# A change to a kernel

A Trainium2 kernel in raw Bass. Each change is traced through the code before it is run; then its result is given, and at the end why.

## The inputs

From the reference program:

~~~python
kernel_name = 'mk_xattn_ffn_d2_seqx_r4_b1fe95'
~~~

The reference program's inputs, by name, type and shape:

~~~text
x: float32 [4, 512, 256]
ctx_1024: float32 [4, 1024, 256]
mask_BxS2_bk0: bool [4, 1024]
L0_xattn_ln_x_g: float32 [256]
L0_xattn_ln_x_b: float32 [256]
L0_xattn_ln_l_g: float32 [256]
L0_xattn_ln_l_b: float32 [256]
L0_xattn_q_gamma: float32 [64]
L0_xattn_k_gamma: float32 [64]
L0_xattn_W_q: float32 [256, 256]
L0_xattn_W_kv: float32 [256, 512]
L0_xattn_W_out: float32 [256, 256]
L0_xattn_b_out: float32 [256]
L0_ffn_gate_w: float32 [16, 256]
L0_ffn_w_gate: float32 [16, 256, 128]
L0_ffn_w_up: float32 [16, 256, 128]
L0_ffn_w_down: float32 [16, 128, 256]
L0_ffn_ws_gate: float32 [256, 128]
L0_ffn_ws_up: float32 [256, 128]
L0_ffn_ws_down: float32 [128, 256]
L1_ffn_ln1_weight: float32 [256]
L1_ffn_ln1_bias: float32 [256]
L1_ffn_ln2_weight: float32 [256]
L1_ffn_ln2_bias: float32 [256]
L1_ffn_qkv_weight: float32 [384, 256]
L1_ffn_proj_weight: float32 [256, 256]
L1_ffn_router_weight: float32 [16, 256]
L1_ffn_moe_w1: float32 [16, 512, 256]
L1_ffn_moe_w2: float32 [16, 256, 512]
~~~

## The kernel

This version passes the check below. Parts that the changes do not touch are left out, as marked.

~~~python
from contextlib import ExitStack
import numpy as np
import concourse.bass as bass
from concourse import mybir
F32 = mybir.dt.float32
F32R = mybir.dt.float32r
F16 = mybir.dt.float16
I32 = mybir.dt.int32
U32 = mybir.dt.uint32
U8 = mybir.dt.uint8
ALU = mybir.AluOpType
ACT = mybir.ActivationFunctionType
AX = mybir.AxisListType
P = 128
B, S, D = 4, 512, 256
KC = D // P
TB = S // P
NT = B * TB
SC = 1024
CTB = SC // P
H0, DH0 = 4, 64
NPAIR = H0 // 2
KT0 = TB + CTB
NG = B * 3
E = 16
M0 = 128
F1 = 512
FC1 = F1 // P
NSLOT0 = (2 * NT * P + E * (P - 1)) // P
CAP1 = -(-(NT * P * 2 * 5) // (E * 4))
RT1 = -(-CAP1 // P)
NSLOT1 = E * RT1
H1, KV1, DH1 = 16, 4, 16
NRING = 6
NXG = 4
NYG = 4
RSQRT_SEED = float(0x5F3759DF)
BIG = 1e30
COLS = ("ln_x_g0", "ln_x_g1", "ln_x_b0", "ln_x_b1", "ln_l_g0", "ln_l_g1", "ln_l_b0", "ln_l_b1",
# ... lines 40 to 46 stand in the diff
def bc(ap, axis, n):
    a = ap.unsqueeze(axis)
    shape = list(a.shape)
    shape[axis] = n
    return a.broadcast_to(shape)
class BankRing:
    def __init__(self, banks, n, unit_done, evacuated):
        self.banks, self.n, self.unit_done, self.evac = banks, n, unit_done, evacuated
        self.unit = {}
    def take(self, pe, key):
        u = len(self.unit)
        self.unit[key] = u
        if u >= self.n:
            pe.wait_ge(self.evac[u % self.n], u // self.n)
        return self.bank(key)
    def bank(self, key):
        return self.banks[:, self.unit[key] % self.n, :]
    def done(self, key):
        return self.unit[key] + 1
    def evacuated(self, key):
        return self.evac[self.unit[key] % self.n]
    def wait_done(self, eng, key):
        eng.wait_ge(self.unit_done, self.done(key))
    def wait_evacuated(self, eng, key):
        eng.wait_ge(self.evacuated(key), self.unit[key] // self.n + 1)
def build(nc, a, out):
    ctx = ExitStack()
    with ctx:
        def sb(name, shape, dt=F32):
            return ctx.enter_context(nc.sbuf_tensor(name, shape, dt))
        def sem(name):
            return ctx.enter_context(nc.semaphore(name))
# ... lines 79 to 82 left out
        before = sb("before", [P, P], F16)
# ... lines 84 to 129 left out
        def place(at, name, shape, dt=F32):
            size = int(np.prod(shape[1:])) * {F16: 2, U8: 1}.get(dt, 4)
            t = nc.alloc_sbuf_tensor_at(name, shape, dt, offset=at[0])
            at[0] += -(-size // 32) * 32
            assert at[0] <= arena, (name, at[0], arena)
            return t
        at = [-(-base // 64) * 64]
# ... lines 137 to 141 left out
        qkv_w = place(at, "qkv_w", [P, KC, QKV])
# ... lines 143 to 172 left out
        at = [phase_at]
# ... lines 174 to 178 left out
        at = [ctx_at]
# ... lines 180 to 184 left out
        xg2 = place(at, "xg2", [P, NXG, D])
        assert at[0] <= work_at
        at = [work_at]
        un = place(at, "un", [P, B, D])
        uT = place(at, "uT", [P, KC, B * P])
        cprob = place(at, "cprob", [P, 2, SC])
        cprobT = place(at, "cprobT", [P, 2, SC])
        csum = place(at, "csum", [P, 3, 4])
        cmax = place(at, "cmax", [P, 2, 4])
        dn = place(at, "dn", [P, B, D])
        dT = place(at, "dT", [P, KC, B * P])
        hid = place(at, "hid", [P, 2, B, D])
        l_n = place(at, "l_n", [P, B, D])
        lT = place(at, "lT", [P, KC, B * P])
        qkv = place(at, "qkv", [P, B, QKV])
        prod = place(at, "prod", [P, B, D])
        at = [hT_at]
        att_s = place(at, "att_s", [P, B, H1, B])
        att_d = place(at, "att_d", [P, B, H1, B])
# ... lines 204 to 209 stand in the diff
        e_gu = place(at, "e_gu", [P, KC, E, 2 * M0])
        e_dn = place(at, "e_dn", [P, E, D])
        xg = place(at, "xg", [P, NXG, D])
        xgT = place(at, "xgT", [P, 3, D])
        silu = place(at, "silu", [P, 2, M0])
        up = place(at, "up", [P, 2, M0])
        mid = place(at, "mid", [P, 2, M0])
        midT = place(at, "midT", [P, 2, P])
        ysb = place(at, "ysb", [P, 3, D])
        ring_psum = ctx.enter_context(nc.psum_tensor("ring_psum", [P, NRING, 512], F32))
        acc_psum = ctx.enter_context(nc.psum_tensor("acc_psum", [P, 2, 512], F32))
        h_rows = nc.dram_tensor("h_rows", (NT * P, D), F32).ap()
        l_rows = nc.dram_tensor("l_rows", (NT * P, D), F32).ap()
        y2_rows = nc.dram_tensor("y2_rows", (E * CAP1, D), F32).ap()
        y_rows = nc.dram_tensor("y_rows", (NSLOT0 * P, D), F32).ap()
        x_loaded = [sem(f"x_loaded{b}") for b in range(B)]
        ctx_loaded = [sem(f"ctx_loaded{i}") for i in range(2)]
        small_loaded = sem("small_loaded")
        wa_loaded = sem("wa_loaded")
# ... lines 229 to 234 left out
        ln_applied = sem("ln_applied")
# ... lines 236 to 247 left out
        picks_ready = sem("picks_ready")
        rrow_ready = sem("rrow_ready")
        rowhot_ready = sem("rowhot_ready")
        out_stored = sem("out_stored")
        e_loaded = sem("e_loaded")
        shared_mid = sem("shared_mid")
        shared_added = sem("shared_added")
        tilehot_ready = sem("tilehot_ready")
        eslot_ready = sem("eslot_ready")
        slots_ready = sem("slots_ready")
        gathered = [sem(f"gathered{i}") for i in range(NXG)]
        silu_ready = sem("silu_ready")
        y_stored = [sem(f"y_stored{i}") for i in range(3)]
        y_gathered = [sem(f"y_gathered{i}") for i in range(NYG)]
        combined = sem("combined")
        ctx_n_loaded = sem("ctx_n_loaded")
        ctx_t_loaded = sem("ctx_t_loaded")
        wd_loaded = sem("wd_loaded")
        cmax_ready = sem("cmax_ready")
# ... lines 267 to 272 stand in the diff
        rl_diff = sem("rl_diff")
        rl_exp = sem("rl_exp")
        picks2_ready = sem("picks2_ready")
        hots2_ready = sem("hots2_ready")
        slots2_ready = sem("slots2_ready")
        gathered2 = [sem(f"gathered2_{i}") for i in range(NXG)]
        w_loaded = [sem(f"w_loaded{i}") for i in range(NW)]
        y2_stored = [sem(f"y2_stored{i}") for i in range(3)]
        y2_gathered = [sem(f"y2_gathered{i}") for i in range(NYG)]
        finished = sem("finished")
        ring = BankRing(ring_psum, NRING, unit_done, evacuated)
        def col(name):
            i = COLS.index(name)
            return cols[:, i:i + 1]
        def row(name):
            o, n = ROWS[name]
            return rows[:, o:o + n]
        ln_order = [0, 1]
        for b in range(B):
            ln_order.append(3 * b + 2)
            if b + 1 < B:
                ln_order.append(3 * b + 3)
            if b:
                ln_order.append(("h", b - 1))
            if b + 1 < B:
                ln_order.append(3 * b + 4)
        ln_order.append(("h", B - 1))
        ln_order.append(("c", 0))
        for i in range(NSTEP):
            if i % B == 2 and i // B + 1 < TB:
# ... lines 303 to 310 stand in the diff
        def tile_of(n):
            return n % B * TB + n // B
# ... lines 313 to 318 stand in the diff
            def transposes(g):
                pe.wait_ge(ln_applied, ln_at[g] + 1)
                for k in range(KC):
                    bank = ring.take(pe, ("xT", g, k))
                    for t in range(TB):
                        last = pe.transpose(bank[:, t * P:(t + 1) * P], xn[:, g % 2, t, k * P:(k + 1) * P], ident[:, :])
                    last.then_inc(unit_done, 1)
            def projections(g):
                project_keys(g)
                project_rows(g)
            def project_keys(g):
                for k in range(KC):
                    ring.wait_evacuated(pe, ("xT", g, k))
                for p in range(NPAIR):
                    bank = ring.take(pe, ("kT", g, p))
                    for k in range(KC):
                        last = pe.matmul(bank, wkv[:, k, p * P:(p + 1) * P], xnT[:, g % 2, k, :],
                                         start=(k == 0), stop=(k == KC - 1))
                    last.then_inc(unit_done, 1)
# ... lines 338 to 402 left out
            def expert_norm_transposes(b):
                pe.wait_ge(ln_applied, ln_at["h", b] + 1)
# ... lines 405 to 540 left out
            def turn_tokens(key, ln_key, src):
                pe.wait_ge(ln_applied, ln_at[ln_key] + 1)
                for k in range(KC):
                    bank = ring.take(pe, key + (k,))
                    for s in range(B):
                        last = pe.transpose(bank[:, s * P:(s + 1) * P], src[:, s, k * P:(k + 1) * P], ident[:, :])
                    last.then_inc(unit_done, 1)
            def context_scores(n):
# ... lines 549 to 552 left out
                for half in range(2):
                    bank = ring.take(pe, ("cs", n, half))
                    for k in range(KC):
                        last = pe.matmul(bank, uT[:, k, s * P:(s + 1) * P], ctx_t[:, k, s, half * 512:(half + 1) * 512],
                                         start=(k == 0), stop=(k == KC - 1))
                    last.then_inc(unit_done, 1)
            def context_turn(n):
                for half in range(2):
                    ring.wait_evacuated(pe, ("cs", n, half))
                for half in range(2):
                    bank = ring.take(pe, ("cp", n, half))
                    for t in range(4):
                        o = half * 512 + t * P
                        last = pe.transpose(bank[:, t * P:(t + 1) * P], cprob[:, n % 2, o:o + P], ident[:, :])
                    last.then_inc(unit_done, 1)
            def context_values(n):
                for half in range(2):
                    ring.wait_evacuated(pe, ("cp", n, half))
                bank = ring.take(pe, ("co", n))
                for t in range(CTB):
                    last = pe.matmul(bank[:, 0:D], cprobT[:, n % 2, t * P:(t + 1) * P], ctx_n[:, n % B, t, :],
                                     start=(t == 0), stop=(t == CTB - 1))
                last.then_inc(unit_done, 1)
            def project_qkv(c):
                for k in range(KC):
                    ring.wait_evacuated(pe, ("dT", c, k))
                for s in range(B):
                    bank = ring.take(pe, ("qkv", c, s))
                    for k in range(KC):
                        last = pe.matmul(bank[:, 0:QKV], dT[:, k, s * P:(s + 1) * P], qkv_w[:, k, :],
                                         start=(k == 0), stop=(k == KC - 1))
                    last.then_inc(unit_done, 1)
            def turn_attention(c):
                pe.wait_ge(att_done, c + 1)
                for k in range(KC):
                    bank = ring.take(pe, ("oT", c, k))
                    for s in range(B):
                        last = pe.transpose(bank[:, s * P:(s + 1) * P], att_o[:, s, k * P:(k + 1) * P], ident[:, :])
                    last.then_inc(unit_done, 1)
            def project_out(c):
                for k in range(KC):
                    ring.wait_evacuated(pe, ("oT", c, k))
                for i in range(2):
                    bank = ring.take(pe, ("po", c, i))
                    for t in range(2):
                        for k in range(KC):
                            last = pe.matmul(bank[:, t * D:(t + 1) * D], dT[:, k, (2 * i + t) * P:(2 * i + t + 1) * P],
                                             proj_w[:, k, :], start=(k == 0), stop=(k == KC - 1))
                    last.then_inc(unit_done, 1)
            def router2(c):
                for k in range(KC):
                    ring.wait_evacuated(pe, ("lT", c, k))
                bank = ring.take(pe, ("rt", c))
                for s in range(B):
                    for k in range(KC):
                        last = pe.matmul(bank[:, s * E:(s + 1) * E], lT[:, k, s * P:(s + 1) * P], router_w[:, k, :],
                                         start=(k == 0), stop=(k == KC - 1))
                last.then_inc(unit_done, 1)
            turn_tokens(("uT", 0), ("c", 0), un)
            pe.wait_ge(ctx_t_loaded, 16 * KC * B)
            pe.wait_ge(ctx_n_loaded, 16 * 2 * B)
            pe.wait_ge(wd_loaded, 48)
            for i in range(NSTEP):
                if i < NT:
                    context_scores(i)
                if 1 <= i <= NT:
                    context_turn(i - 1)
                if 2 <= i <= NT + 1:
# ... lines 621 to 638 stand in the diff
            pe.matmul(bank[:, 0:NT * E], ones16[:, :], earlier[:, 0:NT, :].rearrange("p t e -> p (t e)"),
                      start=False, stop=True).then_inc(unit_done, 1)
            pe.wait_ge(hots2_ready, 1)
            slot_sources(("source", 1), NSLOT1)
            def expert_turn(e):
                for k in range(KC):
                    bank = ring.take(pe, ("eT", e, k))
                    for r in range(RT1):
                        s, n = e * RT1 + r, min(P, CAP1 - r * P)
                        if k == 0:
                            pe.wait_ge(gathered2[s % NXG], 16 * (s // NXG + 1))
                        last = pe.transpose(bank[:, r * P:r * P + n], xg2[0:n, s % NXG, k * P:(k + 1) * P], ident[0:n, 0:n])
                    last.then_inc(unit_done, 1)
            def expert_up(e):
                for k in range(KC):
                    ring.wait_evacuated(pe, ("eT", e, k))
                pe.wait_ge(w_loaded[e % NW], 32 * (e // NW + 1))
                for f in range(FC1):
                    bank = ring.take(pe, ("h1", e, f))
# ... lines 658 to 678 left out
        def _(sp):
# ... lines 680 to 685 left out
            def load_ctx(c):
                if c >= 2:
                    g = (c - 2) // 2 * 3 + (c - 2) % 2 + 1
                    sp.wait_ge(ln_applied, ln_at[g] + 1)
                sp.dma_start(ctx_in[:, c % 2, :, :],
                             a["ctx"][c // 2, (c % 2) * S:(c % 2 + 1) * S, :].rearrange("(t p) d -> p t d", p=P)).then_inc(ctx_loaded[c % 2], 16)
            def store_normalized(b):
                sp.wait_ge(ln_applied, ln_at["h", b] + 1)
# ... lines 694 to 712 left out
            for s in range(NSLOT0):
# ... lines 714 to 718 left out
                elif s % 2 == 0 and s // 2 < KC * B + 2 * B:
                    b, half = divmod(s // 2 - KC * B, 2)
                    sp.dma_start(ctx_n[:, b, half * 4:half * 4 + 4, :],
                                 a["ctx"][b, half * 512:half * 512 + 512, :].rearrange("(t p) d -> p t d", p=P)).then_inc(ctx_n_loaded, 16)
            def load_expert(e):
                if e == 0:
                    ring.wait_done(sp, ("co", NT - 1))
# ... lines 726 to 729 left out
            for c in range(TB):
# ... lines 731 to 733 left out
                sp.wait_ge(ln_applied, ln_at["l", c] + 1)
                sp.dma_start(l_rows.rearrange("(s c p) d -> p s c d", s=B, c=TB)[:, :, c, :], l_n[:, :, :]).then_inc(l_stored, 16)
# ... lines 736 to 747 left out
        def _(pool):
            count = [0]
            def link(ins):
                count[0] += 1
                ins.then_inc(pool_step, 1)
                pool.wait_ge(pool_step, count[0])
# ... lines 754 to 771 left out
            def add_bias(b):
                pool.wait_ge(ln_applied, ln_at[3 * b] + 1)
                pool.wait_ge(small_loaded, 48)
                xs = x[:, TB * b:TB * b + TB, :]
                pool.tensor_tensor(xs, xs, bc(row("b_out"), 1, TB), ALU.add).then_inc(bias_added, 1)
            def queries_twice(b):
# ... lines 778 to 780 left out
                pool.tensor_tensor(qdup[:, :, 1, :], qn[:, :, :].rearrange("p t (h e) -> p (t h) e", h=H0),
                                   bc(rq[:, :], 2, DH0), ALU.mult).then_inc(qdup_ready, 1)
# ... lines 783 to 801 left out
                pool.tensor_tensor(mid[:, t % 2, :], silu[:, t % 2, :], up[:, t % 2, :], ALU.mult).then_inc(shared_mid, 1)
                if t >= 2:
                    add_shared(pool, t - 2)
            for t in (NT - 2, NT - 1):
                add_shared(pool, t)
            pool.wait_ge(slots_ready, 1)
            pool.wait_ge(hn_stored, 16 * B)
            for s in range(NSLOT0):
                if s >= NXG:
                    ring.wait_done(pool, ("xgT", s - NXG))
                pool.indirect_dma_start(xg[:, s % NXG, :], None, h_rows,
                                        bass.IndirectOffsetOnAxis(ap=source[:, s:s + 1], axis=0)).then_inc(gathered[s % NXG], 16)
            for i in range(3):
                pool.wait_ge(y_stored[i], 16 * len(range(i, NSLOT0, 3)))
            def gather_results(n):
                if n >= NYG:
                    pool.wait_ge(combined, n - NYG + 1)
                for k in range(2):
                    pool.indirect_dma_start(yg[:, n % NYG, k, :], None, y_rows,
# ... lines 821 to 828 stand in the diff
                if s >= NXG:
                    ring.wait_done(pool, ("eT", (s - NXG) // RT1, KC - 1))
                n = min(P, CAP1 - s % RT1 * P)
                pool.indirect_dma_start(xg2[0:n, s % NXG, :], None, l_rows,
                                        bass.IndirectOffsetOnAxis(ap=source[0:n, s:s + 1], axis=0)).then_inc(gathered2[s % NXG], 16)
            for i in range(3):
                pool.wait_ge(y2_stored[i], 16 * len(range(i, NSLOT1, 3)))
            for t in range(NT):
                if t >= NYG:
                    pool.wait_ge(finished, t - NYG + 1)
                else:
                    pool.wait_ge(combined, NT)
                for k in range(2):
                    pool.indirect_dma_start(yg[:, t % NYG, k, :], None, y2_rows,
                                            bass.IndirectOffsetOnAxis(ap=slot_u[:, t, k:k + 1], axis=0)).then_inc(y2_gathered[t % NYG], 16)
        @block.scalar
        def _(act):
            act.dma_start(wkv[:, :, :], a["wkv"]).then_inc(wa_loaded, 16)
            act.dma_start(wq[:, :, :], a["wq"]).then_inc(wa_loaded, 16)
# ... lines 848 to 869 left out
            def copies(key, dst):
                ring.wait_done(act, key)
                act.activation(dst, ring.bank(key), ACT.Copy).then_inc(ring.evacuated(key), 1)
            def copies_part(key, dst, n):
                ring.wait_done(act, key)
                act.activation(dst, ring.bank(key)[:, 0:n], ACT.Copy).then_inc(ring.evacuated(key), 1)
            def values(g):
# ... lines 877 to 879 left out
                for i in range(2):
                    copies(("v", g, i), vals[:, gg * TB + 2 * i:gg * TB + 2 * i + 2, :].rearrange("p t d -> p (t d)"))
            def queries(b):
                if b:
                    act.wait_ge(qdup_ready, 2 * b)
                for i in range(2):
                    copies(("q", 3 * b, i), qn[:, 2 * i:2 * i + 2, :].rearrange("p t d -> p (t d)"))
# ... lines 887 to 905 left out
            def expert_norm_turned(b):
                for k in range(KC):
                    copies(("hT", b, k), hT[:, k, b * S:(b + 1) * S])
# ... lines 909 to 972 left out
                    if s >= 3:
                        act.wait_ge(y_stored[s % 3], 16 * (s // 3))
                    if s == 0:
                        act.wait_ge(shared_added, NT)
                    copies_part(("y", s), ysb[:, s % 3, :], D)
            for k in range(KC):
                copies(("uT", 0, k), uT[:, k, :])
            for i in range(NSTEP):
                if i < NT:
                    if i >= 2:
                        ring.wait_done(act, ("cp", i - 2, 1))
                        if i >= 3:
                            act.wait_ge(x2_done, i - 2)
                    act.wait_ge(cmax_ready, i + 1)
                    for half in range(2):
                        key = ("cs", i, half)
                        act.activation(cprob[:, i % 2, half * 512:(half + 1) * 512], ring.bank(key), ACT.Exp,
                                       bias=cmax[:, i % 2, 3:4], scale=CSCALE,
                                       accum_out=csum[:, i % 3, half:half + 1]).then_inc(ring.evacuated(key), 1)
# ... lines 992 to 1003 stand in the diff
                        if c >= 2:
                            ring.wait_done(act, ("po", c - 2, 1))
                        ring.wait_done(act, key)
                        act.activation(dT[:, k, :], ring.bank(key), ACT.Identity, bias=col(f"ln1_b{k}"),
                                       scale=col(f"ln1_w{k}")).then_inc(ring.evacuated(key), 1)
                if phase == 3 and 0 <= c - 1 < TB:
                    if c >= 2:
                        act.wait_ge(att_done, c - 1)
                    for s in range(B):
# ... lines 1013 to 1029 stand in the diff
            def expert_turned(e):
                key = ("eT", e, 0)
                if e >= 2:
                    ring.wait_done(act, ("h1", e - 2, FC1 - 1))
                copies_part(key, eT[:, e % 2, 0, :], CAP1)
            expert_turned(0)
            for e in range(E):
                for j in range(FC1):
                    key = ("h1", e, j)
                    if e >= 2:
                        ring.wait_done(act, ("h2", e - 2, RT1 - 1))
                    ring.wait_done(act, key)
                    act.activation(h1[:, e % 2, j, :], ring.bank(key)[:, 0:CAP1], ACT.Gelu_apprx_tanh).then_inc(ring.evacuated(key), 1)
                if e + 1 < E:
                    expert_turned(e + 1)
        @block.vector
        def _(dve):
            count = [0]
            turn = [0]
            def link(ins):
                count[0] += 1
                ins.then_inc(dve_step, 1)
                dve.wait_ge(dve_step, count[0])
            def rsqrt(dst, var, n, scale, floor, add):
# ... lines 1054 to 1057 left out
                for i in range(3):
                    link(dve.tensor_tensor(t, y, y, ALU.mult))
                    link(dve.scalar_tensor_tensor(t, t, -0.5, v, ALU.mult, ALU.mult))
                    last = dve.scalar_tensor_tensor(dst if i == 2 else y, t, 1.5, y, ALU.add, ALU.mult)
# ... lines 1062 to 1064 left out
            def normalize(key):
                i = ln_at[key]
                if isinstance(key, tuple) and key[0] == "l":
                    src = hid[:, key[1] % 2, :, :]
# ... lines 1069 to 1099 left out
                if kind == "a":
                    if key >= 2:
                        ring.wait_done(dve, ("xT", key - 2, 1))
                    dst = xn[:, key % 2, :, :]
                elif kind == "h":
                    dst = hn[:, 0, :, :]
# ... lines 1106 to 1108 left out
                else:
                    c = key[1]
                    dst = {"c": un, "d": dn, "l": l_n}[kind]
                    if key == ("c", 0):
                        ring.wait_done(dve, ("y", NSLOT0 - 1))
                    if c:
                        ring.wait_done(dve, ({"c": "uT", "d": "dT", "l": "lT"}[kind], c - 1, KC - 1))
                        if kind == "l":
                            dve.wait_ge(l_stored, 16 * c)
                for t in range(TB):
                    if kind == "l":
                        dve.scalar_tensor_tensor(dst[:, t, :], src[:, t, :], mv[:, i % 4, t, 0:1], row("ln2_w"), ALU.subtract, ALU.mult)
                    else:
                        last = dve.tensor_scalar(dst[:, t, :], src[:, t, :], mv[:, i % 4, t, 0:1], rstd[:, i % 4, t:t + 1],
                                                 ALU.subtract, ALU.mult)
                if kind == "l":
                    turned = dve.tensor_copy(lnt[:, 0, :], lnt[:, 1, :])
                    link(turned)
                    for t in range(TB):
                        last = dve.scalar_tensor_tensor(dst[:, t, :], dst[:, t, :], rstd[:, i % 4, t:t + 1], row("ln2_b"),
                                                        ALU.mult, ALU.add)
                last.then_inc(ln_applied, 1)
# ... lines 1131 to 1153 left out
            def key_norms(g, n):
                b, gg = divmod(g, 3)
                ring.wait_evacuated(dve, ("ss", g + n - 1))
                dst = rkey[:, b % 2, gg * TB:(gg + n) * TB, :].rearrange("p t h -> p (t h)")
                src = kss[:, gg:gg + n, :].rearrange("p g h -> p (g h)")
                rsqrt(dst, src, n * TB * H0, 1.0 / DH0, 1e-16, False).then_inc(rkey_ready, n)
            def query_norms(b):
# ... lines 1161 to 1168 left out
                dve.tensor_tensor(qdup[:, :, 0, :], qn[:, :, :].rearrange("p t (h e) -> p (t h) e", h=H0),
                                  bc(rq[:, :], 2, DH0), ALU.mult).then_inc(qdup_ready, 1)
# ... lines 1171 to 1176 left out
            def add_probs(b, p, j):
# ... lines 1178 to 1186 left out
                dst = psums[:, m % 2, :]
                if j == 0:
                    dve.tensor_copy(dst, src).then_inc(psums_added, 1)
                else:
                    dve.tensor_tensor(dst, dst, src, ALU.add).then_inc(psums_added, 1)
# ... lines 1192 to 1210 left out
            def choose(b):
# ... lines 1212 to 1227 left out
                link(dve.scalar_tensor_tensor(weight[:, ts, :], top8[:, :, 0:2], 2.5, bc(wtmp[:, :, 1], 2, 2), ALU.mult, ALU.mult))
                pick_experts(b)
            def pick_experts(b):
                ts = slice(TB * b, TB * b + TB)
                for k in range(2):
                    last = dve.tensor_tensor(pick[:, k, ts, :], bc(iota[:, 0:E], 1, TB), bc(idxf[:, :, k], 2, E), ALU.is_equal)
# ... lines 1234 to 1240 left out
            def place_choices(b):
# ... lines 1242 to 1245 left out
                for k in range(2):
                    tmp = ptmp[:, k * TB:(k + 1) * TB, :]
                    ins = dve.tensor_tensor(tmp, pick[:, k, ts, :], counted, ALU.mult)
                    if k == 1 and b < B - 1:
                        ins.then_inc(ring.evacuated(key), 1)
                        ring.wait_evacuated(dve, key)
                    else:
                        link(ins)
# ... lines 1254 to 1317 left out
            def one_hots(dst, n, places):
                return dve.tensor_tensor(dst.rearrange("p t k j -> p (t k) j"), bc(iota16[:, 0:n], 1, 2 * NT),
                                         bc(places[:, :, :].rearrange("p t k -> p (t k)"), 2, n), ALU.is_equal)
            def tile_onehots(n):
                hot = tilehot[:, :, :, 0:n]
                link(one_hots(hot, n, rtile16))
                return dve.tensor_tensor(hot.rearrange("p t k j -> p (t k) j"), hot.rearrange("p t k j -> p (t k) j"),
                                         bc(token16[:, :, :].rearrange("p t k -> p (t k)"), 2, n), ALU.mult)
            link(dve.tensor_tensor(ecmp[:, 0:E, :], bc(etiles[:, 0, :], 2, E), bc(thresholds[:, :], 1, E), ALU.is_gt))
# ... lines 1327 to 1329 left out
            for k in range(2):
                link(dve.tensor_tensor(ptmp[:, :, :], pick[:, k, :, :], bc(etiles[:, 0, :], 1, NT), ALU.mult))
                link(dve.tensor_reduce(dest_f[:, :, k], ptmp[:, :, :], AX.X, ALU.add))
            link(dve.tensor_tensor(rtile[:, :, :], rtile[:, :, :], dest_f[:, :, :], ALU.add))
            ins = dve.tensor_scalar(dest_f[:, :, :], rtile[:, :, :], float(P), None, ALU.mult)
            link(ins)
# ... lines 1336 to 1343 left out
            link(dve.tensor_tensor(ecmp[:, 0:NSLOT0, :], bc(etiles[:, 2, :], 1, NSLOT0), bc(iota[:, 0:NSLOT0], 2, E), ALU.is_le))
# ... lines 1345 to 1352 left out
            def copy_out(key, dst, n):
                ring.wait_done(dve, key)
                dve.tensor_copy(dst, ring.bank(key)[:, 0:n]).then_inc(ring.evacuated(key), 1)
            for i in range(NSLOT0 + 3):
                if i < NSLOT0:
                    if i >= 3:
                        ring.wait_done(dve, ("gu", i - 3))
                    copy_out(("xgT", i), xgT[:, i % 3, :], D)
# ... lines 1361 to 1368 left out
                if 2 <= i <= NSLOT0 + 1:
# ... lines 1370 to 1372 left out
                    copy_out(("mT", s), midT[:, s % 2, :], P)
# ... lines 1374 to 1386 left out
            def context_max(n):
                if n >= 2:
                    for half in range(2):
                        ring.wait_evacuated(dve, ("cs", n - 2, half))
                for half in range(2):
                    ring.wait_done(dve, ("cs", n, half))
                    last = dve.tensor_reduce(cmax[:, n % 2, half:half + 1], ring.bank(("cs", n, half)), AX.X, ALU.max)
# ... lines 1394 to 1396 left out
            def add_context(n):
                t, key = tile_of(n), ("co", n)
# ... lines 1399 to 1402 left out
                                         ALU.mult, ALU.add).then_inc(ring.evacuated(key), 1)
                ring.wait_evacuated(dve, key)
                dve.tensor_copy(csum[:, n % 3, 2:3], csum[:, n % 3, 3:4]).then_inc(x2_done, 1)
            def attend_scores(c):
                for s in range(B):
                    ring.wait_evacuated(dve, ("qkv", c, s))
                if c:
                    dve.wait_ge(att_diff, c)
                for k in range(B):
                    n = B - k
                    q = qkv[:, k:B, 0:H1 * DH1].rearrange("p s (g r d) -> p s g r d", g=KV1, d=DH1)
                    key = bc(bc(qkv[:, k, H1 * DH1:(H1 + KV1) * DH1].rearrange("p (g d) -> p g d", d=DH1), 2, H1 // KV1), 1, n)
                    pr = prod[:, 0:n, :].rearrange("p s (g r d) -> p s g r d", g=KV1, d=DH1)
                    for s in range(n):
                        last = dve.tensor_tensor(pr[:, s], q[:, s], key[:, s], ALU.mult)
                    link(last)
                    last = dve.tensor_reduce(att_s[:, k:B, :, k], prod[:, 0:n, :].rearrange("p s (h d) -> p s h d", d=DH1), AX.X, ALU.add)
                    link(last)
                link(dve.tensor_reduce(att_m[:, 0, :, :], att_s[:, :, :, :], AX.X, ALU.max))
# ... lines 1422 to 1458 stand in the diff
                    ring.wait_done(dve, key)
                    xs = hid[:, c % 2, 2 * i:2 * i + 2, :]
                    dve.tensor_tensor(xs, ring.bank(key).rearrange("p (t d) -> p t d", t=2), xs, ALU.add).then_inc(ring.evacuated(key), 1)
                for i in range(2):
                    ring.wait_evacuated(dve, ("po", c, i))
            def router_diff(c):
                key = ("rt", c)
                ring.wait_done(dve, key)
                logits = ring.bank(key)[:, 0:B * E].rearrange("p (s e) -> p s e", e=E)
                link(dve.tensor_reduce(rm[:, 0, :], logits, AX.X, ALU.max))
                dve.tensor_tensor(rl[:, 0, :, :], logits, bc(rm[:, 0, :], 2, E), ALU.subtract).then_inc(ring.evacuated(key), 1)
                ring.wait_evacuated(dve, key)
                dve.tensor_copy(rm[:, 1, :], rm[:, 0, :]).then_inc(rl_diff, 1)
            def choose2(c):
                ts = slice(c, NT, TB)
                dve.wait_ge(rl_exp, c + 1)
                link(dve.tensor_reduce(rm[:, 0, :], rl[:, 1, :, :], AX.X, ALU.add))
                link(dve.reciprocal(rm[:, 1, :], rm[:, 0, :]))
                link(dve.tensor_tensor(score[:, :, :], rl[:, 1, :, :], bc(rm[:, 1, :], 2, E), ALU.mult))
                for s in range(B):
                    last = dve.max(top8[:, s, :], score[:, s, :])
                link(last)
                for s in range(B):
                    last = dve.max_index(idx8[:, s, :], top8[:, s, :], score[:, s, :])
                link(last)
                link(dve.tensor_copy(idxf[:, :, :], idx8[:, :, 0:2]))
                dve.tensor_copy(weight2[:, ts, :], top8[:, :, 0:2])
                for k in range(2):
                    last = dve.tensor_tensor(pick[:, k, ts, :], bc(iota[:, 0:E], 1, B), bc(idxf[:, :, k], 2, E), ALU.is_equal)
                link(last)
                link(dve.tensor_tensor(chosen[:, ts, :], pick[:, 0, ts, :], pick[:, 1, ts, :], ALU.add))
                counts = earlier[:, c + 1:NT + 1:TB, :]
                if c:
                    link(dve.tensor_tensor(counts, earlier[:, c:NT:TB, :], chosen[:, ts, :], ALU.add))
                else:
                    link(dve.tensor_copy(counts, chosen[:, ts, :]))
            for i in range(NSTEP):
# ... lines 1496 to 1507 stand in the diff
                    for n in range(B * (c + 1), B * (c + 2)):
                        combine(n)
                    dve.wait_ge(combined, B * (c + 2))
                    normalize(("c", c + 1))
                if phase == 1 and 0 <= c - 1 < TB:
                    normalize(("d", c - 1))
                    start_hidden(c - 1)
# ... lines 1515 to 1527 stand in the diff
                                        bc(earlier[:, b * TB, :], 1, TB), ALU.add)
                if b < B - 1:
                    link(ins)
            ins.then_inc(picks2_ready, 1)
            for k in range(2):
                link(dve.tensor_tensor(ptmp[:, :, :], pick[:, k, :, :], bc(iota[:, 0:E], 1, NT), ALU.mult))
                link(dve.tensor_reduce(dest_f[:, :, k], ptmp[:, :, :], AX.X, ALU.add))
            key = ("rank2", 0)
            ring.wait_done(dve, key)
            counted = ring.bank(key)[:, 0:NT * E].rearrange("p (t e) -> p t e", e=E)
            for k in range(2):
                link(dve.tensor_tensor(ptmp[:, :, :], pick[:, k, :, :], counted, ALU.mult))
                link(dve.tensor_reduce(rank[:, :, k], ptmp[:, :, :], AX.X, ALU.add))
            dve.tensor_copy(etiles[:, 1, :], ring.bank(key)[:, 0:E]).then_inc(ring.evacuated(key), 1)
            link(dve.tensor_scalar(keep[:, :, :], rank[:, :, :], float(CAP1), None, ALU.is_lt))
            link(dve.tensor_copy(rank_i[:, :, :], rank[:, :, :]))
            link(dve.tensor_scalar(part_i[:, :, :], rank_i[:, :, :], P - 1, None, ALU.bitwise_and))
            link(dve.tensor_copy(rrow16[:, :, :], part_i[:, :, :]))
            link(dve.tensor_scalar(part_i[:, :, :], rank_i[:, :, :], P.bit_length() - 1, None, ALU.arith_shift_right))
# ... lines 1547 to 1559 left out
            def expert_turned(e):
                if e >= 2:
                    ring.wait_done(dve, ("h1", e - 2, FC1 - 1))
                copy_out(("eT", e, 1), eT[:, e % 2, 1, :], CAP1)
# ... lines 1564 to 1574 left out
            dve.wait_ge(x3_done, TB)
# ... lines 1576 to 1625 left out
~~~

## The check

Each version is built for the chip and then run in the instruction-level simulator with its race detector on. The run must end, and the outputs must be finite and agree with the reference within bounds. A version can fail by a data race, a semaphore race, a deadlock, NaN or inf, wrong values, a read of memory that it has not written, or a refusal by the build. The simulator fills memory that was never written with NaN and refuses most reads of bytes that still belong to an earlier tile.

## Change 1, to the kernel above

~~~diff
--- before.py
+++ after.py
@@ -40,7 +40,7 @@
         "ln1_w0", "ln1_w1", "ln1_b0", "ln1_b1", "gamma_q", "gamma_k")
 ROWS = {"b_out": (0, D), "ln2_w": (D, D), "ln2_b": (2 * D, D), "gamma_q": (3 * D, DH0), "gamma_k": (3 * D + DH0, DH0)}
 NROW = 3 * D + 2 * DH0
-NSTEP = NT + 10
+NSTEP = NT + 11
 CSCALE = 0.25
 QKV = (H1 + 2 * KV1) * DH1
 NW = 4
@@ -204,6 +204,7 @@
         att_e = place(at, "att_e", [P, B, H1, B])
         att_m = place(at, "att_m", [P, 2, B, H1])
         att_o = place(at, "att_o", [P, B, D])
+        value_prod = place(at, "value_prod", [P, B - 1, D])
         rl = place(at, "rl", [P, 2, B, E])
         rm = place(at, "rm", [P, 2, B])
         at = [work_at]
@@ -267,6 +268,8 @@
         x2_done = sem("x2_done")
         att_diff = sem("att_diff")
         att_exp = sem("att_exp")
+        att_weights = sem("att_weights")
+        value_step = sem("value_step")
         att_done = sem("att_done")
         x3_done = sem("x3_done")
         l_stored = sem("l_stored")
@@ -303,8 +306,8 @@
                 ln_order.append(("c", i // B + 1))
             if i % B == 1 and 5 <= i < 5 + NT:
                 ln_order.append(("d", (i - 5) // B))
-            if i % B == 2 and 10 <= i:
-                ln_order.append(("l", (i - 10) // B))
+            if i % B == 3 and 11 <= i < 11 + NT:
+                ln_order.append(("l", (i - 11) // B))
         ln_at = {k: i for i, k in enumerate(ln_order)}
         def step(b, p, j):
             return (b * NPAIR + p) * KT0 + j
@@ -313,6 +316,28 @@
         def add_shared(pool, t):
             ring.wait_evacuated(pool, ("sy", t))
             pool.tensor_tensor(x[:, t, :], x[:, t, :], ysb[:, t % 2, :], ALU.add).then_inc(shared_added, 1)
+        values_steps = [0]
+        def attend_values(eng, c):
+            def link(ins):
+                values_steps[0] += 1
+                ins.then_inc(value_step, 1)
+                eng.wait_ge(value_step, values_steps[0])
+            eng.wait_ge(att_weights, c + 1)
+            if c:
+                ring.wait_done(eng, ("oT", c - 1, KC - 1))
+            for k in range(B):
+                n = B - k
+                v = bc(qkv[:, k, (H1 + KV1) * DH1:QKV].rearrange("p (g d) -> p g d", d=DH1), 2, H1 // KV1)
+                dst = att_o if k == 0 else value_prod
+                for s in range(n):
+                    last = eng.tensor_tensor(dst[:, s, :].rearrange("p (g r d) -> p g r d", g=KV1, d=DH1), v,
+                                             bc(att_e[:, k + s, :, k].rearrange("p (g r) -> p g r", g=KV1), 3, DH1), ALU.mult)
+                link(last)
+                if k:
+                    last = eng.tensor_tensor(att_o[:, k:B, :], att_o[:, k:B, :], value_prod[:, 0:n, :], ALU.add)
+                    if k < B - 1:
+                        link(last)
+            last.then_inc(att_done, 1)
         block = ctx.enter_context(nc.Block())
         @block.tensor
         def _(pe):
@@ -621,18 +646,16 @@
                     context_values(i - 2)
                 if i % B == 3 and i // B + 1 < TB:
                     turn_tokens(("uT", i // B + 1), ("c", i // B + 1), un)
+                if i % B == 2 and 10 <= i < 10 + NT:
+                    turn_attention((i - 10) // B)
+                    project_out((i - 10) // B)
                 if i % B == 2 and 6 <= i < 6 + NT:
                     turn_tokens(("dT", (i - 6) // B), ("d", (i - 6) // B), dn)
                 if i % B == 3 and 7 <= i < 7 + NT:
                     project_qkv((i - 7) // B)
-                if i % B == 1 and 9 <= i < 9 + NT:
-                    turn_attention((i - 9) // B)
-                if i % B == 1 and 9 <= i < 9 + NT:
-                    project_out((i - 9) // B)
-                if i % B == 3 and 11 <= i < 11 + NT:
-                    turn_tokens(("lT", (i - 11) // B), ("l", (i - 11) // B), l_n)
-                if i % B == 3 and 11 <= i < 11 + NT:
-                    router2((i - 11) // B)
+                if i % B == 0 and 12 <= i < 12 + NT:
+                    turn_tokens(("lT", (i - 12) // B), ("l", (i - 12) // B), l_n)
+                    router2((i - 12) // B)
             pe.wait_ge(picks2_ready, 1)
             bank = ring.take(pe, ("rank2", 0))
             pe.matmul(bank[:, 0:NT * E], before[:, :], chosen[:, :, :].rearrange("p t e -> p (t e)"), start=True, stop=False)
@@ -821,8 +844,15 @@
                                             bass.IndirectOffsetOnAxis(ap=slot_u[:, tile_of(n), k:k + 1], axis=0)).then_inc(y_gathered[n % NYG], 16)
             for n in range(B):
                 gather_results(n)
+            def add_hidden(c):
+                pool.wait_ge(ln_applied, ln_at["l", c] + 1)
+                pool.tensor_tensor(x[:, c:NT:TB, :], x[:, c:NT:TB, :], hid[:, c % 2, :, :], ALU.add).then_inc(x3_done, 1)
             for n in range(B, NT):
                 gather_results(n)
+            for c in range(TB):
+                if c < TB - 1:
+                    attend_values(pool, c)
+                add_hidden(c)
             pool.wait_ge(slots2_ready, 1)
             pool.wait_ge(l_stored, 16 * TB)
             for s in range(NSLOT1):
@@ -992,12 +1022,16 @@
                 if 1 <= i <= NT:
                     if i >= 3:
                         ring.wait_done(act, ("co", i - 3))
-                    copies(("cp", i - 1, 0), cprobT[:, (i - 1) % 2, 0:512])
+                    for half in range(2):
+                        copies(("cp", i - 1, half), cprobT[:, (i - 1) % 2, half * 512:half * 512 + 512])
                 c, phase = divmod(i, B)
                 if phase == 3 and c + 1 < TB:
                     for k in range(KC):
                         ring.wait_done(act, ("cs", i, 1))
                         copies(("uT", c + 1, k), uT[:, k, :])
+                if phase == 2 and 0 <= c - 2 < TB:
+                    for k in range(KC):
+                        copies(("oT", c - 2, k), dT[:, k, :])
                 if phase == 2 and 0 <= c - 1 < TB:
                     for k in range(KC):
                         key = ("dT", c - 1, k)
@@ -1013,17 +1047,16 @@
                         copies_part(("qkv", c - 1, s), qkv[:, s, :], QKV)
                 if phase == 0 and 0 <= c - 2 < TB:
                     act.wait_ge(att_diff, c - 1)
+                    if c >= 3:
+                        act.wait_ge(att_done, c - 2)
                     act.activation(att_e[:, :, :, :].rearrange("p s h k -> p (s h k)"), att_d[:, :, :, :].rearrange("p s h k -> p (s h k)"),
                                    ACT.Exp, scale=DH1 ** -0.5).then_inc(att_exp, 1)
-                if phase == 1 and 0 <= c - 2 < TB:
+                if phase == 0 and 0 <= c - 3 < TB:
                     for k in range(KC):
-                        copies(("oT", c - 2, k), dT[:, k, :])
-                if phase == 3 and 0 <= c - 2 < TB:
-                    for k in range(KC):
-                        if c >= 3:
-                            ring.wait_done(act, ("rt", c - 3))
-                        copies(("lT", c - 2, k), lT[:, k, :])
-                if phase == 0 and 0 <= c - 3 < TB:
+                        if c >= 4:
+                            ring.wait_done(act, ("rt", c - 4))
+                        copies(("lT", c - 3, k), lT[:, k, :])
+                if phase == 1 and 0 <= c - 3 < TB:
                     act.wait_ge(rl_diff, c - 2)
                     act.activation(rl[:, 1, :, :].rearrange("p s e -> p (s e)"), rl[:, 0, :, :].rearrange("p s e -> p (s e)"),
                                    ACT.Exp).then_inc(rl_exp, 1)
@@ -1422,37 +1455,19 @@
                 if c:
                     dve.wait_ge(att_exp, c)
                 dve.tensor_tensor(att_d[:, :, :, :], att_s[:, :, :, :], bc(att_m[:, 0, :, :], 3, B), ALU.subtract).then_inc(att_diff, 1)
-            def attend_values(c):
+            def attend_weights(c):
                 dve.wait_ge(att_exp, c + 1)
                 link(dve.tensor_reduce(att_m[:, 1, :, :], att_e[:, :, :, :], AX.X, ALU.add))
                 link(dve.reciprocal(att_m[:, 1, :, :], att_m[:, 1, :, :]))
-                link(dve.tensor_tensor(att_e[:, :, :, :], att_e[:, :, :, :], bc(att_m[:, 1, :, :], 3, B), ALU.mult))
-                if c:
-                    ring.wait_done(dve, ("oT", c - 1, KC - 1))
-                for k in range(B):
-                    n = B - k
-                    v = bc(qkv[:, k, (H1 + KV1) * DH1:QKV].rearrange("p (g d) -> p g d", d=DH1), 2, H1 // KV1)
-                    dst = att_o if k == 0 else prod
-                    for s in range(n):
-                        last = dve.tensor_tensor(dst[:, s, :].rearrange("p (g r d) -> p g r d", g=KV1, d=DH1), v,
-                                                 bc(att_e[:, k + s, :, k].rearrange("p (g r) -> p g r", g=KV1), 3, DH1), ALU.mult)
-                    link(last)
-                    if k:
-                        last = dve.tensor_tensor(att_o[:, k:B, :], att_o[:, k:B, :], prod[:, 0:n, :], ALU.add)
-                        if k < B - 1:
-                            link(last)
-                last.then_inc(att_done, 1)
+                dve.tensor_tensor(att_e[:, :, :, :], att_e[:, :, :, :], bc(att_m[:, 1, :, :], 3, B), ALU.mult).then_inc(att_weights, 1)
             def start_hidden(c):
                 i = ln_at["d", c]
                 if c >= 2:
-                    dve.wait_ge(ln_applied, ln_at["l", c - 2] + 1)
+                    dve.wait_ge(x3_done, c - 1)
                 for s in range(B):
                     last = dve.tensor_scalar(hid[:, c % 2, s, :], x[:, c + s * TB, :], mv[:, i % 4, s, 0:1], hid_rstd[:, s:s + 1],
                                              ALU.subtract, ALU.mult)
                 link(last)
-            def add_hidden(c):
-                dve.wait_ge(ln_applied, ln_at["d", c] + 1)
-                dve.tensor_tensor(x[:, c:NT:TB, :], x[:, c:NT:TB, :], hid[:, c % 2, :, :], ALU.add).then_inc(x3_done, 1)
             def add_projection(c):
                 for i in range(2):
                     key = ("po", c, i)
@@ -1496,12 +1511,8 @@
                 c, phase = divmod(i, B)
                 if i < NT:
                     context_max(i)
-                if phase == 2 and 0 <= c - 2 < TB:
+                if phase == 3 and 0 <= c - 2 < TB:
                     add_projection(c - 2)
-                if 1 <= i <= NT:
-                    if i >= 3:
-                        ring.wait_done(dve, ("co", i - 3))
-                    copy_out(("cp", i - 1, 1), cprobT[:, (i - 1) % 2, 512:1024], 512)
                 if 2 <= i <= NT + 1:
                     add_context(i - 2)
                 if phase == 2 and c + 1 < TB:
@@ -1515,13 +1526,14 @@
                 if phase == 3 and 0 <= c - 1 < TB:
                     attend_scores(c - 1)
                 if phase == 0 and 0 <= c - 2 < TB:
-                    attend_values(c - 2)
-                if phase == 2 and 0 <= c - 2 < TB:
+                    attend_weights(c - 2)
+                    if c - 2 == TB - 1:
+                        attend_values(dve, c - 2)
+                if phase == 3 and 0 <= c - 2 < TB:
                     normalize(("l", c - 2))
-                if phase == 3 and 0 <= c - 2 < TB:
-                    router_diff(c - 2)
-                    add_hidden(c - 2)
                 if phase == 0 and 0 <= c - 3 < TB:
+                    router_diff(c - 3)
+                if phase == 1 and 0 <= c - 3 < TB:
                     choose2(c - 3)
             for b in range(1, B):
                 ins = dve.tensor_tensor(earlier[:, b * TB + 1:(b + 1) * TB + 1, :], earlier[:, b * TB + 1:(b + 1) * TB + 1, :],
~~~

### Trace

1. Hunks in order.
 - `NSTEP` goes from 26 to 27.
 - `value_prod` is placed between `att_o` and `rl`, so `rl` and `rm` move up.
 - Semaphores `att_weights` and `value_step` are added.
 - `ln_order`: "l" moves from i=10,14,.. to i=11,15,19,23.
 - `attend_values(eng, c)` becomes shared and uses `value_step`.
 - PE: oT/po move to phase 2, before dT; lT/rt move to phase 0.
 - Pool gains `attend_values` for c=0..2 and `add_hidden` for c=0..3.
 - Scalar: copies both `cp` halves; oT copies move to phase 2, lT to phase 0, the router exp to phase 1; an `att_done` wait is added.
 - Vector: `attend_weights` is split out, `start_hidden` waits on `x3_done`, the cp copy is gone, and projection, l-norm, router and choice move.

2. Step ranges. B=TB=4 and NT=16, so i runs 0..26. The l-norms run at i=11,15,19,23, `router_diff` at 12,16,20,24, the exp and `choose2` at 13,17,21,25. The last trip, 25, is below 27. PE oT/po run at 10,14,18,22 and lT/rt at 12,16,20,24, so every c in 0..3 appears on each engine. `ln_order` near the change is c3 (10), l0 (11), d2 (13), l1 (15), d3 (17), l2 (19), l3 (23). In the old order l0 came at 10 directly after c3, so the sequence and every `ln_at` are unchanged. The `mv[:, i % 4]` slots do not shift, and Vector normalizes in that order.

3. Space. `value_prod` takes 3*256*4 = 3072 bytes at offset 3*1024+512+4096 = 7680 from `hT_at`. With `rl` 512 and `rm` 32 the group ends at 11296, where before it ended at 8224. The printed index `hT[:, k, b * S:(b + 1) * S]` implies KC*2048 elements, 16384 bytes if 4 bytes wide. The declaration of `hT` and what follows it are left out. Under that width the group stays inside. Old readers of `hT` on PE precede `("y", NSLOT0 - 1)`, which Vector awaits at `("c", 0)`; Pool's first write follows `att_weights`, hence that wait.

4. Can Pool reach `attend_values(0)` in time? It sits behind `gather_results(15)`, which waits `combined` >= 12. Vector combines 8..11 at i=6, and 12..15 at i=10 need only gathers already issued. `att_weights` reaches 1 at i=8, so `att_done` 1 comes before PE needs it at i=10. Next, `add_hidden(0)` needs l0 (i=11), which needs po(0), which needs `att_done` 1, already given. `attend_values(1)` needs i=12, `add_hidden(1)` i=15, `attend_values(2)` i=16, and the last two `add_hidden` i=19 and i=23. Consumers: Scalar's qkv copies want `att_done` 1, 2, 3 at i=11, 15, 19. `start_hidden(2)` at i=13 wants `x3_done` 1 and `start_hidden(3)` at i=17 wants 2. All producers come earlier; no cycle appears here.

5. Does the ring close a cycle at the new phase 2? At i=10 number the units cs 0,1; cp 2,3; co 4; oT 5,6; po 7,8; dT 9,10. The last, dT at 10, needs unit 4, evacuated by `add_context(8)` in Vector's step 10. Scalar copies oT, then waits po(0,1), then copies dT; PE issues oT, po, dT, the same order. At i=11 cs 11,12 need oT evacuated, and cp 13,14 need po, freed by `add_projection(0)`. That follows only `context_max(11)`, which needs cs 11,12. co 15 needs dT unit 9. uT takes 16,17. qkv 18..21 need units 12..15; unit 15 is freed by `add_context(9)`, ahead of `attend_scores(1)`. At i=12 lT 27,28 need units 21,22 and rt 29 needs 23. Scalar performs the attention exp (needs `att_diff` 2 from i=11), then lT; PE's rt waits for lT, and `router_diff(0)` for rt. At i=19 the six preceding units are oT, po, dT, so the last two qkv need po(2), freed by `add_projection(2)` at the head of Vector's step 19. The ring drains.

6. Buffer `dT` shared by d and o. oT copies overwrite d(0); its reader `project_qkv(0)` at i=7 precedes the oT transposes on PE, and the Trainium skill's TensorE page states that matmuls complete in program order. d(1) overwrites o(0) only after `ring.wait_done(act, ("po", c - 2, 1))`. At i=22 only oT(3) is written, after `project_qkv(3)` of i=19.

7. Is `value_step` a semaphore race with two incrementers? Each c makes 1+2+2+1 = 6 linked steps; Pool reaches 18 and Vector begins at 19. Pool is traced before Vector, so the counter continues. Vector first passes `ring.wait_done(eng, ("oT", c - 1, KC - 1))` with c=3. PE issued oT(2) after `att_done` >= 3, which follows Pool's eighteenth step. So Vector's increments are ordered after all of Pool's, and 19 cannot be met by Pool alone. The same chain orders `value_prod` and `att_o` between engines, and `att_done` 4.

8. Pool's own hazards. Consecutive Pool instructions do not synchronise the eight cores, by the Trainium skill's GPSIMD page, but each core reads and writes its own 16 partitions, and no operand here crosses partitions. `link(last)` waits for the last multiply; each core is strict FIFO, so the earlier ones are finished too. Operands are SBUF fp32 with at most three free dims; none is in PSUM. `att_o` is fully written at k=0, and `value_prod[:, 0:n, :]` before each add.

9. Overwrites of Pool's inputs. `att_e`: Scalar's exp for c+1 now waits `att_done, c - 2`; at i=12 that is 1, at i=20 it is 3. `qkv`: the copies wait as in step 4. `hid[0]`: rewritten by `start_hidden(2)` after `x3_done` 1. `x[:, c:NT:TB, :]`: Pool adds after l(c), and Vector's d(c), `start_hidden(c)` and contexts of that c are earlier; other c use other rows. `x3_done` reaching TB on Vector still guards the final use, and Pool's part needs only l3, so the later `slots2_ready` wait cannot block it.

10. Removed Vector cp copy. Both halves now follow Scalar's `ring.wait_done(act, ("co", i - 3))`, which covers PE's reads of `cprobT[(i - 1) % 2]`. PE waits both evacuations. `csum` in `add_context(n)` is read after Vector waited both cs(n) evacuations in `context_max(n + 2)`, or, for the last two n, after its wait for co(n - 1), which PE issues after PE waited both cs(n) evacuations. Nothing visible relied on the dropped Vector wait.

11. Router. `rl[:, 0]` for c=1 is written at i=16 after Vector waited `rl_exp` at 13. `rl[:, 1]` is rewritten after `rl_diff` 2, later than `choose2(0)`. lT for k waits rt(k-1): `("rt", c - 4)` with k=c-3. `l_n` waits lT(c-1) and `l_stored`.

12. Weighing. No fault follows from the printed lines. The riskiest new access is Vector reusing `value_prod` and `att_o` after Pool, closed by the `("oT", c - 1, KC - 1)` wait. The remaining doubt is the unseen extent of the `hT` region and the hidden lines. A pass is expected.

Verdict before the run: it passes the check (chance of passing: 86 in 100).

### Result

The version passed the check.

## Why change 1 passed

A near version deadlocked:

~~~text
DeadlockException: Deadlock detected!
simulate(): machine quiescent with 28 timeline(s) still parked — deadlock:
  core 0 I-11995: parked on SemWait { wait: SyncWait { sync_type: semaphore, id: 112, ant_name: Some("unit_done"), wait_mode: sem_ge_imm, wait_value: Some(714), wait_reg: None }, receive_overhead_ns: 7 }
  core 0 I-4597: parked on SemWait { wait: SyncWait { sync_type: semaphore, id: 164, ant_name: Some("att_done"), wait_mode: sem_ge_imm, wait_value: Some(5), wait_reg: None }, receive_overhead_ns: 12 }
[cut]
~~~

From that version to this one:

~~~diff
--- before.py
+++ after.py
@@ -307,5 +307,5 @@
             if i % B == 1 and 5 <= i < 5 + NT:
                 ln_order.append(("d", (i - 5) // B))
-            if i % B == 3 and 11 <= i:
+            if i % B == 3 and 11 <= i < 11 + NT:
                 ln_order.append(("l", (i - 11) // B))
         ln_at = {k: i for i, k in enumerate(ln_order)}
@@ -647,5 +647,5 @@
                 if i % B == 3 and i // B + 1 < TB:
                     turn_tokens(("uT", i // B + 1), ("c", i // B + 1), un)
-                if i % B == 2 and 10 <= i:
+                if i % B == 2 and 10 <= i < 10 + NT:
                     turn_attention((i - 10) // B)
                     project_out((i - 10) // B)
@@ -654,5 +654,5 @@
                 if i % B == 3 and 7 <= i < 7 + NT:
                     project_qkv((i - 7) // B)
-                if i % B == 0 and 12 <= i:
+                if i % B == 0 and 12 <= i < 12 + NT:
                     turn_tokens(("lT", (i - 12) // B), ("l", (i - 12) // B), l_n)
                     router2((i - 12) // B)
~~~

The easiest place to break is the longer loop. `NSTEP = NT + 11` is 27, so `range(NSTEP)` now has a trip i=26, and 26 % 4 is 2. PE's block is guarded by `if i % B == 2 and 10 <= i < 10 + NT:`; the bound 26 excludes that trip, leaving 10, 14, 18, 22 for c=0..3.

The near version had `10 <= i`. At i=26 it calls `turn_attention(4)`, whose `pe.wait_ge(att_done, c + 1)` asks for 5. `attend_values` runs for c=0..2 on Pool and c=3 on Vector, each ending in one `.then_inc(att_done, 1)`, so `att_done` stops at 4. The message shows exactly this: I-4597 parked on `att_done`, wait_value 5. The other printed wait, `unit_done` at 714, is likely a consumer of a later PE unit that PE never reached.

In the kernel before the change, the similarly open `10 <= i` for "l" was harmless: `NSTEP` was 26, so i ended at 25. The other two bounds differ too but cut nothing: i % 4 == 3 stops at 23 and i % 4 == 0 at 24.

The rule comes from the code and the message: a `wait_ge` for a count above the total of its increments never ends.

The trace in hindsight. The forecast was right. Step 2 decided it: it lists PE's oT/po trips as "10,14,18,22", c in 0..3, but does not test trip 26, the one that the upper bound removes and the near version hung on.

Step 4 (Pool's turn), step 5 (ring order) and step 7 (6 linked steps per c, 18 on Pool, Vector from 19) hold on recount. 

Step 3 rested on the left-out extent of the `hT` region; the pass settles that doubt and the hidden lines for the simulator, not for the chip (not run).

To carry over. When a software pipeline's step count grows, evaluate every phase guard at the new last trips, and check that each wait's value is no more than the total of its increments.
